# Tile split into four gather, store and transpose units instead of two halves, with dense-tower operands padded to 128 partitions

A Trainium2 kernel in raw Bass, reviewed for correctness before it was run.

## The reference

~~~python
import numpy as np
import jax
import jax.numpy as jnp
def _softmax(x, axis=-1):
    return jax.nn.softmax(x, axis=axis)
def _gelu(x):
    return jax.nn.gelu(x, approximate=True)
def _silu(x):
    return jax.nn.silu(x)
def _sigmoid(x):
    return jax.nn.sigmoid(x)
def _layernorm(x, axis=-1, eps=1e-05):
    m = jnp.mean(x, axis=axis, keepdims=True)
    v = jnp.var(x, axis=axis, keepdims=True)
    return (x - m) / jnp.sqrt(v + eps)
def _scatter_add(tgt, idx, src, axis=0):
    return tgt.at[idx].add(src)
def _segment_sum(src, seg, n):
    return jax.ops.segment_sum(src, seg, n)
kernel_name = 'mk_dlrm_tower_d1_rec_r8_a10dfa'
def setup_inputs(seed: int=0):
    np.random.seed(seed)
    _w = jnp.asarray
    def _rec_inputs():
        import jax
        import jax.numpy as jnp
        _tk = jax.random.key(seed)
        dense_ctx = jax.random.normal(jax.random.fold_in(_tk, 190), (1024, 16), jnp.float32)
        ids = jnp.stack([jax.random.randint(jax.random.fold_in(_tk, 200 + f), (1024,), 0, v, jnp.int32) for f, v in enumerate([12500, 125000, 125000, 12500, 1250, 125000, 1250, 1000, 1000, 12500, 1000, 1000, 12500, 1250, 1000, 1250, 1000, 125000, 1250, 1250, 125000, 1000, 125000, 1250, 1000, 12500, 1000, 1250, 1250, 1250, 1250, 125000])], axis=1)
        tbl_0 = 0.05 * jax.random.normal(jax.random.fold_in(_tk, 500 + 0), (12500, 32), jnp.float32)
        tbl_1 = 0.05 * jax.random.normal(jax.random.fold_in(_tk, 500 + 1), (125000, 32), jnp.float32)
        tbl_2 = 0.05 * jax.random.normal(jax.random.fold_in(_tk, 500 + 2), (125000, 32), jnp.float32)
        tbl_3 = 0.05 * jax.random.normal(jax.random.fold_in(_tk, 500 + 3), (12500, 32), jnp.float32)
        tbl_4 = 0.05 * jax.random.normal(jax.random.fold_in(_tk, 500 + 4), (1250, 32), jnp.float32)
        tbl_5 = 0.05 * jax.random.normal(jax.random.fold_in(_tk, 500 + 5), (125000, 32), jnp.float32)
        tbl_6 = 0.05 * jax.random.normal(jax.random.fold_in(_tk, 500 + 6), (1250, 32), jnp.float32)
        tbl_7 = 0.05 * jax.random.normal(jax.random.fold_in(_tk, 500 + 7), (1000, 32), jnp.float32)
        tbl_8 = 0.05 * jax.random.normal(jax.random.fold_in(_tk, 500 + 8), (1000, 32), jnp.float32)
        tbl_9 = 0.05 * jax.random.normal(jax.random.fold_in(_tk, 500 + 9), (12500, 32), jnp.float32)
        tbl_10 = 0.05 * jax.random.normal(jax.random.fold_in(_tk, 500 + 10), (1000, 32), jnp.float32)
        tbl_11 = 0.05 * jax.random.normal(jax.random.fold_in(_tk, 500 + 11), (1000, 32), jnp.float32)
        tbl_12 = 0.05 * jax.random.normal(jax.random.fold_in(_tk, 500 + 12), (12500, 32), jnp.float32)
        tbl_13 = 0.05 * jax.random.normal(jax.random.fold_in(_tk, 500 + 13), (1250, 32), jnp.float32)
        tbl_14 = 0.05 * jax.random.normal(jax.random.fold_in(_tk, 500 + 14), (1000, 32), jnp.float32)
        tbl_15 = 0.05 * jax.random.normal(jax.random.fold_in(_tk, 500 + 15), (1250, 32), jnp.float32)
        tbl_16 = 0.05 * jax.random.normal(jax.random.fold_in(_tk, 500 + 16), (1000, 32), jnp.float32)
        tbl_17 = 0.05 * jax.random.normal(jax.random.fold_in(_tk, 500 + 17), (125000, 32), jnp.float32)
        tbl_18 = 0.05 * jax.random.normal(jax.random.fold_in(_tk, 500 + 18), (1250, 32), jnp.float32)
        tbl_19 = 0.05 * jax.random.normal(jax.random.fold_in(_tk, 500 + 19), (1250, 32), jnp.float32)
        tbl_20 = 0.05 * jax.random.normal(jax.random.fold_in(_tk, 500 + 20), (125000, 32), jnp.float32)
        tbl_21 = 0.05 * jax.random.normal(jax.random.fold_in(_tk, 500 + 21), (1000, 32), jnp.float32)
        tbl_22 = 0.05 * jax.random.normal(jax.random.fold_in(_tk, 500 + 22), (125000, 32), jnp.float32)
        tbl_23 = 0.05 * jax.random.normal(jax.random.fold_in(_tk, 500 + 23), (1250, 32), jnp.float32)
        tbl_24 = 0.05 * jax.random.normal(jax.random.fold_in(_tk, 500 + 24), (1000, 32), jnp.float32)
        tbl_25 = 0.05 * jax.random.normal(jax.random.fold_in(_tk, 500 + 25), (12500, 32), jnp.float32)
        tbl_26 = 0.05 * jax.random.normal(jax.random.fold_in(_tk, 500 + 26), (1000, 32), jnp.float32)
        tbl_27 = 0.05 * jax.random.normal(jax.random.fold_in(_tk, 500 + 27), (1250, 32), jnp.float32)
        tbl_28 = 0.05 * jax.random.normal(jax.random.fold_in(_tk, 500 + 28), (1250, 32), jnp.float32)
        tbl_29 = 0.05 * jax.random.normal(jax.random.fold_in(_tk, 500 + 29), (1250, 32), jnp.float32)
        tbl_30 = 0.05 * jax.random.normal(jax.random.fold_in(_tk, 500 + 30), (1250, 32), jnp.float32)
        tbl_31 = 0.05 * jax.random.normal(jax.random.fold_in(_tk, 500 + 31), (125000, 32), jnp.float32)
        _rk = jax.random.fold_in(_tk, 7)
        W_top1 = 0.0606339 * jax.random.normal(jax.random.fold_in(_tk, 801), (272, 512), jnp.float32)
        W_top2 = 0.0441942 * jax.random.normal(jax.random.fold_in(_tk, 802), (512, 256), jnp.float32)
        W_top3 = 0.0625 * jax.random.normal(jax.random.fold_in(_tk, 803), (256, 1), jnp.float32)
        b_top1 = jnp.zeros((512,), jnp.float32)
        b_top2 = jnp.zeros((256,), jnp.float32)
        return (dense_ctx, ids, tbl_0, tbl_1, tbl_2, tbl_3, tbl_4, tbl_5, tbl_6, tbl_7, tbl_8, tbl_9, tbl_10, tbl_11, tbl_12, tbl_13, tbl_14, tbl_15, tbl_16, tbl_17, tbl_18, tbl_19, tbl_20, tbl_21, tbl_22, tbl_23, tbl_24, tbl_25, tbl_26, tbl_27, tbl_28, tbl_29, tbl_30, tbl_31, W_top1, b_top1, W_top2, b_top2, W_top3)
    dense_ctx, ids, tbl_0, tbl_1, tbl_2, tbl_3, tbl_4, tbl_5, tbl_6, tbl_7, tbl_8, tbl_9, tbl_10, tbl_11, tbl_12, tbl_13, tbl_14, tbl_15, tbl_16, tbl_17, tbl_18, tbl_19, tbl_20, tbl_21, tbl_22, tbl_23, tbl_24, tbl_25, tbl_26, tbl_27, tbl_28, tbl_29, tbl_30, tbl_31, W_top1, b_top1, W_top2, b_top2, W_top3 = _rec_inputs()
    def _L0_rec_setup():
        import jax, jax.numpy as jnp
        import numpy as np
        B, N, K = (256, 32, 32)
        CIN_SIZE = [128, 128]
        key = jax.random.key(seed)
        k1, k2, k3 = jax.random.split(key, 3)
        inputs = jax.random.normal(k1, (B, N, K), dtype=jnp.float32)
        W0 = jax.random.normal(k2, (N * N, CIN_SIZE[0]), dtype=jnp.float32) * 0.04
        W1 = jax.random.normal(k3, (N * CIN_SIZE[0], CIN_SIZE[1]), dtype=jnp.float32) * 0.02
        return {'inputs': inputs, 'W0': W0, 'W1': W1}
    _L0_rec_all = _L0_rec_setup()
    _L0_rec_in = {k: v for k, v in _L0_rec_all.items() if k in ('W0', 'W1')}
    del _L0_rec_all
    return {'dense_ctx': dense_ctx, 'ids': ids, 'tbl_0': tbl_0, 'tbl_1': tbl_1, 'tbl_2': tbl_2, 'tbl_3': tbl_3, 'tbl_4': tbl_4, 'tbl_5': tbl_5, 'tbl_6': tbl_6, 'tbl_7': tbl_7, 'tbl_8': tbl_8, 'tbl_9': tbl_9, 'tbl_10': tbl_10, 'tbl_11': tbl_11, 'tbl_12': tbl_12, 'tbl_13': tbl_13, 'tbl_14': tbl_14, 'tbl_15': tbl_15, 'tbl_16': tbl_16, 'tbl_17': tbl_17, 'tbl_18': tbl_18, 'tbl_19': tbl_19, 'tbl_20': tbl_20, 'tbl_21': tbl_21, 'tbl_22': tbl_22, 'tbl_23': tbl_23, 'tbl_24': tbl_24, 'tbl_25': tbl_25, 'tbl_26': tbl_26, 'tbl_27': tbl_27, 'tbl_28': tbl_28, 'tbl_29': tbl_29, 'tbl_30': tbl_30, 'tbl_31': tbl_31, 'W_top1': W_top1, 'b_top1': b_top1, 'W_top2': W_top2, 'b_top2': b_top2, 'W_top3': W_top3, 'L0_rec_W0': _L0_rec_in['W0'], 'L0_rec_W1': _L0_rec_in['W1']}
def reference(dense_ctx, ids, tbl_0, tbl_1, tbl_2, tbl_3, tbl_4, tbl_5, tbl_6, tbl_7, tbl_8, tbl_9, tbl_10, tbl_11, tbl_12, tbl_13, tbl_14, tbl_15, tbl_16, tbl_17, tbl_18, tbl_19, tbl_20, tbl_21, tbl_22, tbl_23, tbl_24, tbl_25, tbl_26, tbl_27, tbl_28, tbl_29, tbl_30, tbl_31, W_top1, b_top1, W_top2, b_top2, W_top3, L0_rec_W0, L0_rec_W1):
    import jax
    import jax.numpy as jnp
    def _L0_rec_ref(inputs, W0, W1):
        import jax, jax.numpy as jnp
        import numpy as np
        B, N, K = (256, 32, 32)
        CIN_SIZE = [128, 128]
        b, n, k = inputs.shape
        x = inputs
        res = []
        for W in (W0, W1):
            prev = x.shape[1]
            z = jnp.einsum('bhd,bmd->bhmd', inputs, x).reshape(b, n * prev, k)
            x = jnp.einsum('bpd,pj->bjd', z, W)
            res.append(x)
        out = jnp.sum(jnp.concatenate(res, axis=1), axis=-1)
        return out
    e = jnp.stack([tbl_0[ids[:, 0]], tbl_1[ids[:, 1]], tbl_2[ids[:, 2]], tbl_3[ids[:, 3]], tbl_4[ids[:, 4]], tbl_5[ids[:, 5]], tbl_6[ids[:, 6]], tbl_7[ids[:, 7]], tbl_8[ids[:, 8]], tbl_9[ids[:, 9]], tbl_10[ids[:, 10]], tbl_11[ids[:, 11]], tbl_12[ids[:, 12]], tbl_13[ids[:, 13]], tbl_14[ids[:, 14]], tbl_15[ids[:, 15]], tbl_16[ids[:, 16]], tbl_17[ids[:, 17]], tbl_18[ids[:, 18]], tbl_19[ids[:, 19]], tbl_20[ids[:, 20]], tbl_21[ids[:, 21]], tbl_22[ids[:, 22]], tbl_23[ids[:, 23]], tbl_24[ids[:, 24]], tbl_25[ids[:, 25]], tbl_26[ids[:, 26]], tbl_27[ids[:, 27]], tbl_28[ids[:, 28]], tbl_29[ids[:, 29]], tbl_30[ids[:, 30]], tbl_31[ids[:, 31]]], axis=1)
    z = _L0_rec_ref(e, L0_rec_W0, L0_rec_W1)
    z = z.reshape(z.shape[0], -1)
    h = jnp.concatenate([z, dense_ctx], axis=1)
    h = jnp.maximum(h @ W_top1 + b_top1, 0.0)
    h = jnp.maximum(h @ W_top2 + b_top2, 0.0)
    y = h @ W_top3
    return y
_drawn_inputs = setup_inputs
def setup_inputs(seed=0):
    import zlib
    import numpy as np
    out = dict(_drawn_inputs(seed))
    spreads = {'b_top1': (0.0, 0.1), 'b_top2': (0.0, 0.1)}
    factors = {'tbl_0': 4.61,
     'tbl_1': 4.969,
     'tbl_2': 4.815,
     'tbl_3': 5.208,
     'tbl_4': 4.885,
     'tbl_5': 4.97,
     'tbl_6': 4.971,
     'tbl_7': 5.186,
     'tbl_8': 5.024,
     'tbl_9': 4.932,
     'tbl_10': 4.631,
     'tbl_11': 5.052,
     'tbl_12': 5.215,
     'tbl_13': 4.79,
     'tbl_14': 4.898,
     'tbl_15': 4.766,
     'tbl_16': 5.259,
     'tbl_17': 5.055,
     'tbl_18': 5.463,
     'tbl_19': 5.092,
     'tbl_20': 4.78,
     'tbl_21': 4.988,
     'tbl_22': 5.023,
     'tbl_23': 5.026,
     'tbl_24': 5.037,
     'tbl_25': 4.935,
     'tbl_26': 4.587,
     'tbl_27': 5.153,
     'tbl_28': 5.121,
     'tbl_29': 5.042,
     'tbl_30': 4.735,
     'tbl_31': 4.638,
     'L0_rec_W1': 8.0}
    for name, (base, spread) in spreads.items():
        noise = np.random.default_rng([zlib.crc32(name.encode()), seed]).standard_normal(out[name].shape)
        drawn = base * np.exp(spread * noise) if base else spread * noise
        out[name] = jnp.asarray(drawn.astype(out[name].dtype))
    for name, factor in factors.items():
        out[name] = (out[name] * factor).astype(out[name].dtype)
    return out
~~~

## The kernel before

This version passed the check below.

~~~python
import concourse.bass as bass
from concourse import mybir
from contextlib import ExitStack
import itertools
F32 = mybir.dt.float32
F32R = mybir.dt.float32r
I32 = mybir.dt.int32
ALU = mybir.AluOpType
ACT = mybir.ActivationFunctionType
AX = mybir.AxisListType
P = 128
N_FIELDS = 32
DIM = 32
SHIFTS = 4
NQ = 4
DUPS = 16
ROWS = N_FIELDS + DUPS
def factors(h, s, t):
    a, b = t // 2, t % 2
    return (h + 4 - 4 * a) % N_FIELDS, (h + 4 + s + 8 * b) % N_FIELDS
def dlrm_cin_tower(nc, dense_t, ids, bases, table, w_top1, vec_in, w_top2, w0_pairs, w0_rest, w1, scratch, out):
    F, D, J = N_FIELDS, DIM, P
    B = out.shape[0]
    ND, H1, H2 = dense_t.shape[0], w_top1.shape[1], w_top2.shape[1]
    TILES = B // P
    BANK = 512
    CHUNKS = P * D // BANK
    TOTAL = TILES * CHUNKS
    PAIRS = TOTAL // 2
    COLS = P * D
    BC = BANK // D
    GU = BC // NQ
    KT1 = 2
    N1, N2 = H1 // P, H2 // P
    WHOLE = 2
    SPLIT = SHIFTS - WHOLE
    RING = 5
    ZB = 3
    RUN = COLS // NQ
    HALVES = 2
    HG = P // NQ // HALVES
    EARLY = 1
    RING16 = 4
    GROUP = 4
    LEAD = 6
    ctx = ExitStack()
    with ctx:
        def sb(name, shape, dt=F32):
            return ctx.enter_context(nc.sbuf_tensor(name, shape, dt))
        def ps(name, shape):
            return ctx.enter_context(nc.psum_tensor(name, shape, F32))
        def sem(name):
            return ctx.enter_context(nc.semaphore(name))
        ident = sb("ident", [P, P])
        idc = sb("idc", [P, TILES, P // NQ], I32)
        base = sb("base", [P, 1], I32)
        rows = sb("rows", [P, TILES, P // NQ], I32)
        w0f = sb("w0f", [P, SHIFTS, J])
        w0h = sb("w0h", [P, SPLIT, J], F32R)
        w0l = sb("w0l", [P, SPLIT, J], F32R)
        w16m = sb("w16m", [3 * F, 2, J], F32R)
        w1s = sb("w1s", [P, F, J])
        wt1 = sb("wt1", [P, KT1, H1])
        wt1d = sb("wt1d", [ND, H1])
        wt2 = sb("wt2", [P, N1, H2])
        dT = sb("dT", [ND, B])
        vec = sb("vec", [P, N1 + 2 * N2])
        emb = [sb(f"emb{i}", [P, P // NQ, D]) for i in range(2)]
        eblk = sb("eblk", [P, P // NQ, NQ, F])
        fac = [sb(f"fac{i}", [P, SHIFTS, BANK]) for i in range(RING)]
        b16 = [sb(f"b16{i}", [F, 2, BANK]) for i in range(RING16)]
        z = [sb(f"z{i}", [P, WHOLE, BANK]) for i in range(ZB)]
        zh = [sb(f"zh{i}", [P, SPLIT, BANK], F32R) for i in range(2)]
        zl = [sb(f"zl{i}", [P, SPLIT, BANK], F32R) for i in range(2)]
        z16 = sb("z16", [F, BANK])
        z16p = [sb(f"z16p{i}", [3 * F, BANK], F32R) for i in range(2)]
        x1 = [sb(f"x1{i}", [P, BC, D]) for i in range(3)]
        x1t = [sb(f"x1t{i}", [P, GU, P]) for i in range(2)]
        G = sb("G", [P, F, P])
        zf = sb("zf", [P, KT1, B])
        h1 = sb("h1", [P, N1, P])
        h2 = sb("h2", [P, N2, P])
        y = [sb(f"y{i}", [1, P]) for i in range(2)]
        XO = [ps(f"XO{i}", [P, BANK]) for i in range(2)]
        U0 = ps("U0", [P, BANK])
        U1 = ps("U1", [P, BANK])
        ZS = ps("ZS", [P, SPLIT, BANK])
        WA = ps("WA", [P, BANK])
        M = ps("M", [P, N1, P])
        const_s = sem("const_s")
        table_loaded = sem("table_loaded")
        ids_loaded = sem("ids_loaded")
        w0_loaded = sem("w0_loaded")
        w1_loaded = sem("w1_loaded")
        tower_loaded = sem("tower_loaded")
        prep = sem("prep")
        eblk_zero = sem("eblk_zero")
        rows_made = sem("rows_made")
        gathered = [[sem(f"gathered{i}{j}") for j in range(HALVES)] for i in range(2)]
        stored = [sem(f"stored{j}") for j in range(HALVES)]
        et_made = sem("et_made")
        eblk_made = sem("eblk_made")
        loaded = [sem(f"loaded{i}") for i in range(RING)]
        loaded16 = [sem(f"loaded16{i}") for i in range(RING16)]
        z_done = sem("z_done")
        zs_done = sem("zs_done")
        z16_done = sem("z16_done")
        zh_done = sem("zh_done")
        zl_done = sem("zl_done")
        z16h_done = sem("z16h_done")
        z16l_done = sem("z16l_done")
        x1_made = sem("x1_made")
        x1_kept = sem("x1_kept")
        xt_made = sem("xt_made")
        xt_kept = sem("xt_kept")
        g_made = sem("g_made")
        g_kept = sem("g_kept")
        summed = sem("summed")
        x2_made = sem("x2_made")
        x2_kept = sem("x2_kept")
        l1_made = sem("l1_made")
        l1_kept = sem("l1_kept")
        l2_made = sem("l2_made")
        l2_kept = sem("l2_kept")
        y_made = sem("y_made")
        y_kept = sem("y_kept")
        y_stored = [sem(f"y_stored{i}") for i in range(2)]
        def wait(eng, s, value):
            if value > 0:
                eng.wait_ge(s, value)
        LOADS = 16 * SHIFTS
        STORES = 16 * 2
        X2_AT, L1_AT, L2_AT, Y_AT = 10, 11, 13, 14
        LAST = CHUNKS * (TILES - 1) + Y_AT + 1
        def place(n, start=0):
            half, s = divmod(n, NQ)
            at = start + P // NQ * s + BC * half
            return slice(at, at + BC)
        def tile_at(i, lag):
            k, n = divmod(i - lag, CHUNKS)
            return k if n == 0 and 0 <= k < TILES else None
        block = ctx.enter_context(nc.Block())
        @block.sync
        def _(eng):
            eng.dma_start(idc[:, :, :], ids).then_inc(ids_loaded, 16)
            eng.dma_start(base[:, :], bases).then_inc(ids_loaded, 16)
            eng.dma_start(z[0][:, 0, :].rearrange("p (t j) -> p t j", j=J), w0_pairs[0]).then_inc(w0_loaded, 16)
            eng.dma_start(z[1][:, 0, :].rearrange("p (t j) -> p t j", j=J), w0_pairs[1]).then_inc(w0_loaded, 16)
            eng.dma_start(z[0][0:F, 1, 0:2 * J].rearrange("p (x j) -> p x j", j=J), w0_rest[0]).then_inc(w0_loaded, 16)
            eng.dma_start(z[1][0:F, 1, 0:2 * J].rearrange("p (x j) -> p x j", j=J), w0_rest[1]).then_inc(w0_loaded, 16)
            eng.dma_start(w1s[:, :, :], w1.rearrange("(h m) j -> m h j", m=P)).then_inc(w1_loaded, 16)
            eng.dma_start(wt1[:, :, :], w_top1[0:KT1 * P, :].rearrange("(t p) n -> p t n", p=P)).then_inc(tower_loaded, 16)
            eng.dma_start(wt1d[:, :], w_top1[KT1 * P:KT1 * P + ND, :]).then_inc(tower_loaded, 16)
            eng.dma_start(wt2[:, :, :], w_top2.rearrange("(t p) n -> p t n", p=P)).then_inc(tower_loaded, 16)
            eng.dma_start(vec[:, :], vec_in).then_inc(tower_loaded, 16)
            eng.dma_start(dT[:, :], dense_t).then_inc(tower_loaded, 16)
            def store(k, half):
                par = k % 2
                eng.wait_ge(gathered[par][half], 16 * HG * (k // 2 + 1))
                for row, n in ((0, P), (F, NQ * DUPS)):
                    dst = bass.AP(scratch.tensor, scratch.offset + (k * ROWS + row) * COLS + BANK * half,
                                  [[RUN, n], [1, BANK]])
                    eng.dma_start(dst, emb[par][0:n, HG * half:HG * half + HG, :].rearrange("p g d -> p (g d)"))\
                       .then_inc(stored[half], 16)
            def load(k, n):
                i = CHUNKS * k + n
                half, s = divmod(n, NQ)
                at = scratch.offset + k * ROWS * COLS + RUN * s + BANK * half
                if s == 0:
                    eng.wait_ge(stored[half], STORES * (k + 1))
                wait(eng, zs_done, i - RING + 1)
                for a in range(2):
                    eng.dma_start(fac[i % RING][:, a, :],
                                  bass.AP(scratch.tensor, at + (4 - 4 * a) * COLS, [[COLS, F], [0, 4], [1, BANK]]))\
                       .then_inc(loaded[i % RING], 16)
                for b in range(2):
                    eng.dma_start(fac[i % RING][:, 2 + b, :],
                                  bass.AP(scratch.tensor, at + (4 + 8 * b) * COLS, [[COLS, F], [COLS, 4], [1, BANK]]))\
                       .then_inc(loaded[i % RING], 16)
                if n % 2 == 0:
                    p = i // 2
                    wait(eng, z16_done, p - RING16 + 1)
                    for side in range(2):
                        eng.dma_start(b16[p % RING16][:, side, :],
                                      bass.AP(scratch.tensor, at + side * (F // 2) * COLS,
                                              [[COLS, F // 2], [RUN, 2], [1, BANK]])).then_inc(loaded16[p % RING16], 16)
            def result(k):
                eng.wait_ge(y_kept, k + 1)
                eng.dma_start(out[P * k:P * k + P, :].rearrange("b o -> o b"), y[k % 2][:, :]).then_inc(y_stored[k % 2], 16)
            store(0, 0)
            for i in range(TOTAL):
                k, n = divmod(i, CHUNKS)
                load(k, n)
                if i + EARLY < TOTAL and (i + EARLY) % NQ == 0:
                    j = (i + EARLY) // NQ
                    store(j // HALVES, j % HALVES)
                if n == 0 and k > 2:
                    result(k - 3)
            result(TILES - 3)
            result(TILES - 2)
            result(TILES - 1)
            for par in range(2):
                eng.wait_ge(y_stored[par], 16 * (TILES // 2))
        @block.gpsimd
        def _(eng):
            eng.memset(ident[:, :], 0.0).then_inc(const_s, 1)
            eng.wait_ge(const_s, 1)
            eng.affine_select(out=ident[:, :], in_=ident[:, :], compare_op=ALU.not_equal, fill=1.0,
                              base=0, pattern=[[-1, P]], channel_multiplier=1).then_inc(const_s, 1)
            eng.wait_ge(rows_made, 1)
            for k in range(TILES):
                par = k % 2
                for half in range(HALVES):
                    if k > 1:
                        eng.wait_ge(stored[half], STORES * (k - 1))
                        eng.wait_ge(et_made, HALVES * (k - 2) + half + 1)
                    for g in range(HG * half, HG * half + HG):
                        if g % GROUP == 0:
                            wait(eng, zs_done, CHUNKS * (k - 1) + g // GROUP - LEAD)
                        eng.indirect_dma_start(emb[par][:, g, :], None, table,
                                               bass.IndirectOffsetOnAxis(rows[:, k, g:g + 1], 0))\
                           .then_inc(gathered[par][half], 16)
        @block.scalar
        def _(eng):
            def copy(dst, src):
                return eng.activation(dst, src, ACT.Copy)
            def z_high(i):
                eng.wait_ge(zs_done, i + 1)
                wait(eng, x1_made, i - 1)
                copy(zh[i % 2][:, :, :], ZS[:, :, :]).then_inc(zh_done, 1)
            def z16_high(p):
                eng.wait_ge(z16_done, p + 1)
                wait(eng, x1_made, 2 * p - 2)
                for q in range(2):
                    copy(z16p[p % 2][F * q:F * q + F, :], z16[:, :]).then_inc(z16h_done, 1)
            def x1_copy(i):
                eng.wait_ge(x1_made, i + 1)
                wait(eng, xt_made, i - 2)
                wait(eng, summed, i - 2)
                copy(x1[i % 3][:, :, :], XO[i % 2][:, :].rearrange("p (b d) -> p b d", d=D)).then_inc(x1_kept, 1)
            def xt_copy(i):
                eng.wait_ge(xt_made, i + 1)
                wait(eng, g_made, i - 1)
                copy(x1t[i % 2][:, :, :], U0[:, :].rearrange("p (u m) -> p u m", m=P)).then_inc(xt_kept, 1)
            def eblk_copy(k, half, part):
                if part == 0:
                    eng.wait_ge(et_made, HALVES * k + half + 1)
                    wait(eng, g_made, CHUNKS * (k - 1) + NQ * half + NQ)
                for v in (2 * part, 2 * part + 1):
                    r = slice(F * v, F * v + F)
                    copy(eblk[r, 16 * half:16 * half + 16, v, :].rearrange("p (g s) h -> p g s h", s=NQ),
                         WA[r, :].rearrange("p (g h s) -> p g s h", g=NQ, s=NQ)).then_inc(eblk_made, 1)
            def g_copy(i):
                k, n = divmod(i, CHUNKS)
                eng.wait_ge(g_made, i + 1)
                if n == 0:
                    wait(eng, x2_made, k)
                copy(G[:, :, place(n)], U1[:, :].rearrange("p (b h) -> p h b", h=F)).then_inc(g_kept, 1)
            def x2_copy(k):
                eng.wait_ge(x2_made, k + 1)
                copy(zf[:, 1, P * k:P * k + P], WA[:, 0:P]).then_inc(x2_kept, 1)
            def hidden1(k):
                eng.wait_ge(l1_made, k + 1)
                wait(eng, l2_made, k)
                for a in range(N1):
                    eng.activation(h1[:, a, :], M[:, a, :], ACT.Relu, bias=vec[:, a:a + 1]).then_inc(l1_kept, 1)
            def hidden2(k):
                eng.wait_ge(l2_made, k + 1)
                wait(eng, y_made, k)
                for a in range(N2):
                    eng.activation(h2[:, a, :], M[:, a, :], ACT.Relu, bias=vec[:, N1 + a:N1 + a + 1]).then_inc(l2_kept, 1)
            def y_copy(k):
                eng.wait_ge(y_made, k + 1)
                wait(eng, y_stored[k % 2], 16 * (k // 2))
                copy(y[k % 2][:, :], M[0:1, 0, :]).then_inc(y_kept, 1)
            eng.wait_ge(const_s, 2)
            copy(h2[:, 0, 0:1], ident[:, 0:1]).then_inc(table_loaded, 1)
            eng.wait_ge(table_loaded, 1)
            eng.wait_ge(tower_loaded, 16 * 5)
            eng.wait_ge(eblk_zero, 1)
            for i in range(-1, LAST + 1):
                if 0 <= i - 1 < TOTAL:
                    x1_copy(i - 1)
                if 0 <= i - 2 < TOTAL:
                    xt_copy(i - 2)
                if 0 <= i - 3 < TOTAL:
                    g_copy(i - 3)
                if 0 <= i + 1 < TOTAL:
                    z_high(i + 1)
                    if (i + 1) % 2 == 0:
                        z16_high((i + 1) // 2)
                for part in range(2):
                    j = i - part
                    if 0 <= j < TOTAL and j % NQ == 0:
                        eblk_copy(*divmod(j // NQ, HALVES), part)
                if tile_at(i, X2_AT + 1) is not None:
                    x2_copy(tile_at(i, X2_AT + 1))
                if tile_at(i, L1_AT + 1) is not None:
                    hidden1(tile_at(i, L1_AT + 1))
                if tile_at(i, L2_AT + 1) is not None:
                    hidden2(tile_at(i, L2_AT + 1))
                if tile_at(i, Y_AT + 1) is not None:
                    y_copy(tile_at(i, Y_AT + 1))
        @block.vector
        def _(eng):
            eng.wait_ge(ids_loaded, 16 * 2)
            ids_flat = idc[:, :, :].rearrange("p k g -> p (k g)")
            every = bass.AP(base[:, :].tensor, base[:, :].offset, [list(base[:, :].ap[0]), [0, TILES * P // NQ]])
            eng.tensor_tensor(rows[:, :, :].rearrange("p k g -> p (k g)"), ids_flat, every, ALU.add).then_inc(rows_made, 1)
            eng.memset(eblk[:, :, :, :], 0.0).then_inc(eblk_zero, 1)
            eng.wait_ge(w0_loaded, 16 * 4)
            rest, other = (z[q][0:F, 1, 0:2 * J].rearrange("p (x j) -> p x j", j=J) for q in range(2))
            eng.tensor_tensor(w0f[:, :, :].rearrange("p t j -> p (t j)"), z[0][:, 0, :], z[1][:, 0, :], ALU.add).then_inc(prep, 1)
            eng.tensor_tensor(rest, rest, other, ALU.add).then_inc(prep, 1)
            eng.wait_ge(prep, 2)
            eng.tensor_copy(w0h[:, :, :], w0f[:, WHOLE:, :]).then_inc(prep, 1)
            eng.tensor_copy(w16m[0:F, :, :], rest).then_inc(prep, 1)
            eng.tensor_copy(w16m[2 * F:3 * F, :, :], rest).then_inc(prep, 1)
            eng.wait_ge(prep, 5)
            eng.tensor_tensor(w0l[:, :, :], w0f[:, WHOLE:, :], w0h[:, :, :].bitcast(F32), ALU.subtract).then_inc(prep, 1)
            eng.tensor_tensor(w16m[F:2 * F, :, :], rest, w16m[0:F, :, :].bitcast(F32), ALU.subtract).then_inc(prep, 1)
            eng.wait_ge(prep, 7)
            def products(i):
                s = i % RING
                eng.wait_ge(loaded[s], LOADS * (i // RING + 1))
                wait(eng, x1_made, i - ZB + 1)
                f = fac[s][:, :, :]
                equal = bass.AP(f.tensor, f.offset, [list(f.ap[0]), [0, 2], [1, BANK]])
                eng.tensor_tensor(z[i % ZB][:, :, :], equal, fac[s][:, 2:4, :], ALU.mult).then_inc(z_done, 1)
            def products_split(i):
                s = i % RING
                f = fac[s][:, :, :]
                wait(eng, zl_done, i)
                equal = bass.AP(f.tensor, f.offset + BANK, [list(f.ap[0]), [0, 2], [1, BANK]])
                eng.tensor_tensor(ZS[:, :, :], equal, fac[s][:, 2:4, :], ALU.mult).then_inc(zs_done, 1)
            def products16(p):
                eng.wait_ge(loaded16[p % RING16], 16 * 2 * (p // RING16 + 1))
                wait(eng, z16h_done, 2 * p)
                wait(eng, z16l_done, p)
                eng.tensor_tensor(z16[:, :], b16[p % RING16][:, 0, :], b16[p % RING16][:, 1, :], ALU.mult).then_inc(z16_done, 1)
            def z_low(i):
                eng.wait_ge(zh_done, i + 1)
                wait(eng, x1_made, i - 1)
                eng.tensor_tensor(zl[i % 2][:, :, :], ZS[:, :, :], zh[i % 2][:, :, :].bitcast(F32), ALU.subtract)\
                   .then_inc(zl_done, 1)
            def z16_low(p):
                eng.wait_ge(z16h_done, 2 * p + 2)
                zp = z16p[p % 2]
                eng.tensor_tensor(zp[2 * F:3 * F, :], z16[:, :], zp[0:F, :].bitcast(F32), ALU.subtract).then_inc(z16l_done, 1)
            def sum_d(i):
                eng.wait_ge(x1_kept, i + 1)
                k, n = divmod(i, CHUNKS)
                eng.tensor_reduce(zf[:, 0, place(n, P * k)], x1[i % 3][:, :, :], AX.X, ALU.add).then_inc(summed, 1)
            for i in range(-2, TOTAL + 2):
                if i + 2 < TOTAL:
                    products(i + 2)
                if 0 <= i + 1 < TOTAL:
                    z_low(i + 1)
                    if (i + 1) % 2 == 0:
                        z16_low((i + 1) // 2)
                if i + 2 < TOTAL:
                    products_split(i + 2)
                    if (i + 2) % 2 == 0:
                        products16((i + 2) // 2)
                if i - 2 >= 0:
                    sum_d(i - 2)
        @block.tensor
        def _(eng):
            def products(i):
                zb, b, o = z[i % ZB], i % 2, XO[i % 2][:, :]
                wait(eng, x1_kept, i - 1)
                eng.wait_ge(z_done, i + 1)
                for t in range(WHOLE):
                    eng.matmul(o, w0f[:, t, :], zb[:, t, :], start=(t == 0), stop=False)
                eng.wait_ge(zh_done, i + 1)
                for t in range(SPLIT):
                    eng.matmul(o, w0h[:, t, :], zh[b][:, t, :], start=(WHOLE == 0 and t == 0), stop=False)
                    eng.matmul(o, w0l[:, t, :], zh[b][:, t, :], start=False, stop=False)
                eng.wait_ge(zl_done, i + 1)
                for t in range(SPLIT):
                    eng.matmul(o, w0h[:, t, :], zl[b][:, t, :], start=False, stop=False)
                eng.wait_ge(z16l_done, i // 2 + 1)
                eng.matmul(o, w16m[:, i % 2, :], z16p[i // 2 % 2][:, :], start=False, stop=True).then_inc(x1_made, 1)
            def transposes(i):
                eng.wait_ge(x1_kept, i + 1)
                wait(eng, xt_kept, i)
                flat = x1[i % 3][:, :, :].rearrange("p b d -> p (b d)")
                for u in range(GU):
                    t = eng.transpose(U0[:, P * u:P * u + P], flat[:, P * u:P * u + P], ident[:, :])
                t.then_inc(xt_made, 1)
            def emb_transposes(k, half):
                eng.wait_ge(gathered[k % 2][half], 16 * HG * (k // 2 + 1))
                wait(eng, eblk_made, NQ * (HALVES * k + half))
                wait(eng, x2_kept, k if half else k - 1)
                for q in range(NQ):
                    g = HG * half + NQ * q
                    t = eng.transpose(WA[:, P * q:P * q + P], emb[k % 2][:, g:g + NQ, :].rearrange("p g d -> p (g d)"), ident[:, :])
                t.then_inc(et_made, 1)
            def g_products(i):
                k, n = divmod(i, CHUNKS)
                half, s = divmod(n, NQ)
                eng.wait_ge(xt_kept, i + 1)
                wait(eng, g_kept, i)
                if s == 0:
                    eng.wait_ge(eblk_made, NQ * (HALVES * k + half + 1))
                for u in range(GU):
                    m = eng.matmul(U1[:, P * u:P * u + P], x1t[i % 2][:, u, :],
                                   eblk[:, 16 * half + NQ * u + s, :, :].rearrange("p v h -> p (v h)"), start=True, stop=True)
                m.then_inc(g_made, 1)
            def x2_products(k):
                eng.wait_ge(g_kept, CHUNKS * (k + 1))
                wait(eng, x2_kept, k)
                wait(eng, eblk_made, min(NQ * (HALVES * (k + 1) + 1), NQ * HALVES * TILES))
                for h in range(F):
                    m = eng.matmul(WA[:, 0:P], w1s[:, h, :], G[:, h, :], start=(h == 0), stop=(h == F - 1))
                m.then_inc(x2_made, 1)
            def hidden1(k):
                rows = slice(P * k, P * k + P)
                eng.wait_ge(x2_kept, k + 1)
                eng.wait_ge(summed, CHUNKS * (k + 1))
                wait(eng, y_kept, k)
                for a in range(N1):
                    cols = slice(P * a, P * a + P)
                    for c in range(KT1):
                        eng.matmul(M[:, a, :], wt1[:, c, cols], zf[:, c, rows], start=(c == 0), stop=False)
                    m = eng.matmul(M[:, a, :], wt1d[:, cols], dT[:, rows], start=False, stop=True)
                m.then_inc(l1_made, 1)
            def hidden2(k):
                eng.wait_ge(l1_kept, N1 * (k + 1))
                for a in range(N2):
                    cols = slice(P * a, P * a + P)
                    for c in range(N1):
                        m = eng.matmul(M[:, a, :], wt2[:, c, cols], h1[:, c, :], start=(c == 0), stop=(c == N1 - 1))
                m.then_inc(l2_made, 1)
            def result(k):
                eng.wait_ge(l2_kept, N2 * (k + 1))
                for a in range(N2):
                    w = N1 + N2 + a
                    m = eng.matmul(M[0:1, 0, :], vec[:, w:w + 1], h2[:, a, :], start=(a == 0), stop=(a == N2 - 1))
                m.then_inc(y_made, 1)
            eng.wait_ge(const_s, 2)
            eng.wait_ge(prep, 7)
            eng.wait_ge(w1_loaded, 16)
            eng.wait_ge(tower_loaded, 16 * 5)
            for i in range(LAST):
                if i < TOTAL:
                    products(i)
                if i < TOTAL and i % NQ == 0:
                    emb_transposes(*divmod(i // NQ, HALVES))
                if 0 <= i - 1 < TOTAL:
                    transposes(i - 1)
                if 0 <= i - 2 < TOTAL:
                    g_products(i - 2)
                if tile_at(i, X2_AT) is not None:
                    x2_products(tile_at(i, X2_AT))
                if tile_at(i, L1_AT) is not None:
                    hidden1(tile_at(i, L1_AT))
                if tile_at(i, L2_AT) is not None:
                    hidden2(tile_at(i, L2_AT))
                if tile_at(i, Y_AT) is not None:
                    result(tile_at(i, Y_AT))
def kernel(**inputs):
    import numpy as np
    import concourse.bacc as bacc
    from concourse.bass_utils import run_bass_kernel_spmd
    F, D = N_FIELDS, DIM
    ids = np.asarray(inputs["ids"])
    batch = ids.shape[0]
    w0 = np.asarray(inputs["L0_rec_W0"])
    n_out = w0.shape[1]
    first = np.zeros((2, P, SHIFTS, n_out), w0.dtype)
    for h in range(F):
        for s in range(4):
            for t in range(SHIFTS):
                a, b = factors(h, s, t)
                first[0, 4 * h + s, t] = w0[F * a + b]
                if a != b:
                    first[1, 4 * h + s, t] = w0[F * b + a]
    rest = np.zeros((2, F, 2, n_out), w0.dtype)
    for h in range(F // 2):
        for x in range(2):
            rest[0, 2 * h + x, x] = w0[F * h + h + F // 2]
            rest[1, 2 * h + x, x] = w0[F * (h + F // 2) + h]
    tiles = ids.reshape(batch // P, NQ, P // NQ, F).transpose(3, 1, 0, 2).reshape(P, batch // P, P // NQ)
    tables = [np.asarray(inputs[f"tbl_{f}"]) for f in range(F)]
    starts = [0] + list(itertools.accumulate(len(t) for t in tables))[:F - 1]
    bases = np.repeat(np.array(starts, ids.dtype), NQ).reshape(P, 1)
    vec = np.concatenate([np.asarray(inputs[n]).reshape(-1, P) for n in ("b_top1", "b_top2", "W_top3")]).T
    laid = {"dense_t": np.asarray(inputs["dense_ctx"]).T, "ids": tiles, "W_top1": inputs["W_top1"], "vec": vec,
            "W_top2": inputs["W_top2"], "W0_pairs": first, "W0_rest": rest, "W1": inputs["L0_rec_W1"],
            "bases": bases, "table": np.concatenate(tables)}
    nc = bacc.Bacc("TRN2", target_bir_lowering=False, num_devices=1)
    arrays, aps = {}, {}
    for name, value in laid.items():
        a = np.ascontiguousarray(value)
        arrays[f"in_{name}"] = a
        aps[name] = nc.dram_tensor(f"in_{name}", a.shape, mybir.dt.from_np(a.dtype), kind="ExternalInput").ap()
    scratch = nc.dram_tensor("scratch", (batch // P, ROWS, P * D), F32).ap()
    out = nc.dram_tensor("out_y", (batch, 1), F32, kind="ExternalOutput").ap()
    dlrm_cin_tower(nc, aps["dense_t"], aps["ids"], aps["bases"], aps["table"], aps["W_top1"], aps["vec"],
                   aps["W_top2"], aps["W0_pairs"], aps["W0_rest"], aps["W1"], scratch, out)
    r = run_bass_kernel_spmd(nc, [arrays], core_ids=[0])
    return r.results[0]["out_y"]
~~~

## The change

The change splits each 128-row tile into four units rather than two halves, so gathering, storing and the block-diagonal embedding operand move in smaller steps. Scratch rows are laid out so that each 512-element chunk is contiguous, and the chunk-to-batch mapping follows through the G copy, the sum over d and the matmuls. The dense input and its weight slice are zero-padded to full 128-partition operands, and the last-layer weight is zero-padded to 128 columns. The embedding transposes and the first half of their copies also move one trip later, the transposes directly behind the products of the next chunk.

~~~diff
--- before.py
+++ after.py
@@ -29,17 +29,19 @@
     PAIRS = TOTAL // 2
     COLS = P * D
     BC = BANK // D
     GU = BC // NQ
+    UNITS = 4
+    PER = CHUNKS // UNITS
+    UG = P // NQ // UNITS
+    WIDTH = UG // NQ
+    URUN = UG * D
     KT1 = 2
     N1, N2 = H1 // P, H2 // P
     WHOLE = 2
     SPLIT = SHIFTS - WHOLE
     RING = 5
     ZB = 3
-    RUN = COLS // NQ
-    HALVES = 2
-    HG = P // NQ // HALVES
     EARLY = 1
     RING16 = 4
     GROUP = 4
     LEAD = 6
@@ -60,12 +62,13 @@
         w0l = sb("w0l", [P, SPLIT, J], F32R)
         w16m = sb("w16m", [3 * F, 2, J], F32R)
         w1s = sb("w1s", [P, F, J])
         wt1 = sb("wt1", [P, KT1, H1])
-        wt1d = sb("wt1d", [ND, H1])
+        wt1d = sb("wt1d", [P, H1])
         wt2 = sb("wt2", [P, N1, H2])
-        dT = sb("dT", [ND, B])
+        dT = sb("dT", [P, B])
         vec = sb("vec", [P, N1 + 2 * N2])
+        wt3 = sb("wt3", [P, N2, P])
         emb = [sb(f"emb{i}", [P, P // NQ, D]) for i in range(2)]
         eblk = sb("eblk", [P, P // NQ, NQ, F])
         fac = [sb(f"fac{i}", [P, SHIFTS, BANK]) for i in range(RING)]
         b16 = [sb(f"b16{i}", [F, 2, BANK]) for i in range(RING16)]
@@ -94,11 +97,13 @@
         w1_loaded = sem("w1_loaded")
         tower_loaded = sem("tower_loaded")
         prep = sem("prep")
         eblk_zero = sem("eblk_zero")
+        tower_zero = sem("tower_zero")
+        wt3_made = sem("wt3_made")
         rows_made = sem("rows_made")
-        gathered = [[sem(f"gathered{i}{j}") for j in range(HALVES)] for i in range(2)]
-        stored = [sem(f"stored{j}") for j in range(HALVES)]
+        gathered = [[sem(f"gathered{i}{j}") for j in range(UNITS)] for i in range(2)]
+        stored = [sem(f"stored{j}") for j in range(UNITS)]
         et_made = sem("et_made")
         eblk_made = sem("eblk_made")
         loaded = [sem(f"loaded{i}") for i in range(RING)]
         loaded16 = [sem(f"loaded16{i}") for i in range(RING16)]
@@ -131,12 +136,11 @@
         LOADS = 16 * SHIFTS
         STORES = 16 * 2
         X2_AT, L1_AT, L2_AT, Y_AT = 10, 11, 13, 14
         LAST = CHUNKS * (TILES - 1) + Y_AT + 1
-        def place(n, start=0):
-            half, s = divmod(n, NQ)
-            at = start + P // NQ * s + BC * half
-            return slice(at, at + BC)
+        def chunk_at(n):
+            unit, x = divmod(n, PER)
+            return slice(PER * x, PER * x + PER), slice(UG * unit, UG * unit + UG)
         def tile_at(i, lag):
             k, n = divmod(i - lag, CHUNKS)
             return k if n == 0 and 0 <= k < TILES else None
         block = ctx.enter_context(nc.Block())
@@ -149,26 +153,26 @@
             eng.dma_start(z[0][0:F, 1, 0:2 * J].rearrange("p (x j) -> p x j", j=J), w0_rest[0]).then_inc(w0_loaded, 16)
             eng.dma_start(z[1][0:F, 1, 0:2 * J].rearrange("p (x j) -> p x j", j=J), w0_rest[1]).then_inc(w0_loaded, 16)
             eng.dma_start(w1s[:, :, :], w1.rearrange("(h m) j -> m h j", m=P)).then_inc(w1_loaded, 16)
             eng.dma_start(wt1[:, :, :], w_top1[0:KT1 * P, :].rearrange("(t p) n -> p t n", p=P)).then_inc(tower_loaded, 16)
-            eng.dma_start(wt1d[:, :], w_top1[KT1 * P:KT1 * P + ND, :]).then_inc(tower_loaded, 16)
             eng.dma_start(wt2[:, :, :], w_top2.rearrange("(t p) n -> p t n", p=P)).then_inc(tower_loaded, 16)
             eng.dma_start(vec[:, :], vec_in).then_inc(tower_loaded, 16)
-            eng.dma_start(dT[:, :], dense_t).then_inc(tower_loaded, 16)
-            def store(k, half):
+            eng.wait_ge(tower_zero, 3)
+            eng.dma_start(wt1d[0:ND, :], w_top1[KT1 * P:KT1 * P + ND, :]).then_inc(tower_loaded, 16)
+            eng.dma_start(dT[0:ND, :], dense_t).then_inc(tower_loaded, 16)
+            def store(k, unit):
                 par = k % 2
-                eng.wait_ge(gathered[par][half], 16 * HG * (k // 2 + 1))
-                for row, n in ((0, P), (F, NQ * DUPS)):
-                    dst = bass.AP(scratch.tensor, scratch.offset + (k * ROWS + row) * COLS + BANK * half,
-                                  [[RUN, n], [1, BANK]])
-                    eng.dma_start(dst, emb[par][0:n, HG * half:HG * half + HG, :].rearrange("p g d -> p (g d)"))\
-                       .then_inc(stored[half], 16)
+                eng.wait_ge(gathered[par][unit], 16 * UG * (k // 2 + 1))
+                for row, n in ((0, F), (F, DUPS)):
+                    dst = bass.AP(scratch.tensor, scratch.offset + (k * ROWS + row) * COLS + NQ * URUN * unit,
+                                  [[COLS, n], [URUN, NQ], [1, URUN]])
+                    eng.dma_start(dst, emb[par][0:NQ * n, UG * unit:UG * unit + UG, :].rearrange("p g d -> p (g d)"))\
+                       .then_inc(stored[unit], 16)
             def load(k, n):
                 i = CHUNKS * k + n
-                half, s = divmod(n, NQ)
-                at = scratch.offset + k * ROWS * COLS + RUN * s + BANK * half
-                if s == 0:
-                    eng.wait_ge(stored[half], STORES * (k + 1))
+                at = scratch.offset + k * ROWS * COLS + BANK * n
+                if n % PER == 0:
+                    eng.wait_ge(stored[n // PER], STORES * (k + 1))
                 wait(eng, zs_done, i - RING + 1)
                 for a in range(2):
                     eng.dma_start(fac[i % RING][:, a, :],
                                   bass.AP(scratch.tensor, at + (4 - 4 * a) * COLS, [[COLS, F], [0, 4], [1, BANK]]))\
@@ -182,19 +186,18 @@
                     wait(eng, z16_done, p - RING16 + 1)
                     for side in range(2):
                         eng.dma_start(b16[p % RING16][:, side, :],
                                       bass.AP(scratch.tensor, at + side * (F // 2) * COLS,
-                                              [[COLS, F // 2], [RUN, 2], [1, BANK]])).then_inc(loaded16[p % RING16], 16)
+                                              [[COLS, F // 2], [BANK, 2], [1, BANK]])).then_inc(loaded16[p % RING16], 16)
             def result(k):
                 eng.wait_ge(y_kept, k + 1)
                 eng.dma_start(out[P * k:P * k + P, :].rearrange("b o -> o b"), y[k % 2][:, :]).then_inc(y_stored[k % 2], 16)
             store(0, 0)
             for i in range(TOTAL):
                 k, n = divmod(i, CHUNKS)
                 load(k, n)
-                if i + EARLY < TOTAL and (i + EARLY) % NQ == 0:
-                    j = (i + EARLY) // NQ
-                    store(j // HALVES, j % HALVES)
+                if i + EARLY < TOTAL and (i + EARLY) % PER == 0:
+                    store(*divmod((i + EARLY) // PER, UNITS))
                 if n == 0 and k > 2:
                     result(k - 3)
             result(TILES - 3)
             result(TILES - 2)
@@ -209,18 +212,18 @@
                               base=0, pattern=[[-1, P]], channel_multiplier=1).then_inc(const_s, 1)
             eng.wait_ge(rows_made, 1)
             for k in range(TILES):
                 par = k % 2
-                for half in range(HALVES):
+                for unit in range(UNITS):
                     if k > 1:
-                        eng.wait_ge(stored[half], STORES * (k - 1))
-                        eng.wait_ge(et_made, HALVES * (k - 2) + half + 1)
-                    for g in range(HG * half, HG * half + HG):
+                        eng.wait_ge(stored[unit], STORES * (k - 1))
+                        eng.wait_ge(et_made, UNITS * (k - 2) + unit + 1)
+                    for g in range(UG * unit, UG * unit + UG):
                         if g % GROUP == 0:
                             wait(eng, zs_done, CHUNKS * (k - 1) + g // GROUP - LEAD)
                         eng.indirect_dma_start(emb[par][:, g, :], None, table,
                                                bass.IndirectOffsetOnAxis(rows[:, k, g:g + 1], 0))\
-                           .then_inc(gathered[par][half], 16)
+                           .then_inc(gathered[par][unit], 16)
         @block.scalar
         def _(eng):
             def copy(dst, src):
                 return eng.activation(dst, src, ACT.Copy)
@@ -241,22 +244,24 @@
             def xt_copy(i):
                 eng.wait_ge(xt_made, i + 1)
                 wait(eng, g_made, i - 1)
                 copy(x1t[i % 2][:, :, :], U0[:, :].rearrange("p (u m) -> p u m", m=P)).then_inc(xt_kept, 1)
-            def eblk_copy(k, half, part):
-                if part == 0:
-                    eng.wait_ge(et_made, HALVES * k + half + 1)
-                    wait(eng, g_made, CHUNKS * (k - 1) + NQ * half + NQ)
-                for v in (2 * part, 2 * part + 1):
+            def eblk_copy(k, unit):
+                eng.wait_ge(et_made, UNITS * k + unit + 1)
+                wait(eng, g_made, CHUNKS * (k - 1) + PER * (unit + 1))
+                many = WIDTH * NQ
+                for v in range(NQ):
                     r = slice(F * v, F * v + F)
-                    copy(eblk[r, 16 * half:16 * half + 16, v, :].rearrange("p (g s) h -> p g s h", s=NQ),
-                         WA[r, :].rearrange("p (g h s) -> p g s h", g=NQ, s=NQ)).then_inc(eblk_made, 1)
+                    copy(eblk[r, many * unit:many * unit + many, v, :].rearrange("p (g s) h -> p g s h", s=NQ),
+                         WA[r, 0:WIDTH * P].rearrange("p (g h s) -> p g s h", g=WIDTH, s=NQ)).then_inc(eblk_made, 1)
             def g_copy(i):
                 k, n = divmod(i, CHUNKS)
                 eng.wait_ge(g_made, i + 1)
                 if n == 0:
                     wait(eng, x2_made, k)
-                copy(G[:, :, place(n)], U1[:, :].rearrange("p (b h) -> p h b", h=F)).then_inc(g_kept, 1)
+                s, g = chunk_at(n)
+                copy(G[:, :, :].rearrange("p h (s b) -> p h s b", s=NQ)[:, :, s, g],
+                     U1[:, :].rearrange("p (s b h) -> p h s b", s=PER, h=F)).then_inc(g_kept, 1)
             def x2_copy(k):
                 eng.wait_ge(x2_made, k + 1)
                 copy(zf[:, 1, P * k:P * k + P], WA[:, 0:P]).then_inc(x2_kept, 1)
             def hidden1(k):
@@ -276,8 +281,9 @@
             eng.wait_ge(const_s, 2)
             copy(h2[:, 0, 0:1], ident[:, 0:1]).then_inc(table_loaded, 1)
             eng.wait_ge(table_loaded, 1)
             eng.wait_ge(tower_loaded, 16 * 5)
+            copy(wt3[:, :, 0], vec[:, N1 + N2:]).then_inc(wt3_made, 1)
             eng.wait_ge(eblk_zero, 1)
             for i in range(-1, LAST + 1):
                 if 0 <= i - 1 < TOTAL:
                     x1_copy(i - 1)
@@ -288,12 +294,10 @@
                 if 0 <= i + 1 < TOTAL:
                     z_high(i + 1)
                     if (i + 1) % 2 == 0:
                         z16_high((i + 1) // 2)
-                for part in range(2):
-                    j = i - part
-                    if 0 <= j < TOTAL and j % NQ == 0:
-                        eblk_copy(*divmod(j // NQ, HALVES), part)
+                if 0 <= i - 1 < TOTAL and (i - 1) % PER == 0:
+                    eblk_copy(*divmod((i - 1) // PER, UNITS))
                 if tile_at(i, X2_AT + 1) is not None:
                     x2_copy(tile_at(i, X2_AT + 1))
                 if tile_at(i, L1_AT + 1) is not None:
                     hidden1(tile_at(i, L1_AT + 1))
@@ -306,8 +310,10 @@
             eng.wait_ge(ids_loaded, 16 * 2)
             ids_flat = idc[:, :, :].rearrange("p k g -> p (k g)")
             every = bass.AP(base[:, :].tensor, base[:, :].offset, [list(base[:, :].ap[0]), [0, TILES * P // NQ]])
             eng.tensor_tensor(rows[:, :, :].rearrange("p k g -> p (k g)"), ids_flat, every, ALU.add).then_inc(rows_made, 1)
+            for part in (wt1d[:, :], dT[:, :], wt3[:, :, :]):
+                eng.memset(part, 0.0).then_inc(tower_zero, 1)
             eng.memset(eblk[:, :, :, :], 0.0).then_inc(eblk_zero, 1)
             eng.wait_ge(w0_loaded, 16 * 4)
             rest, other = (z[q][0:F, 1, 0:2 * J].rearrange("p (x j) -> p x j", j=J) for q in range(2))
             eng.tensor_tensor(w0f[:, :, :].rearrange("p t j -> p (t j)"), z[0][:, 0, :], z[1][:, 0, :], ALU.add).then_inc(prep, 1)
@@ -349,9 +355,11 @@
                 eng.tensor_tensor(zp[2 * F:3 * F, :], z16[:, :], zp[0:F, :].bitcast(F32), ALU.subtract).then_inc(z16l_done, 1)
             def sum_d(i):
                 eng.wait_ge(x1_kept, i + 1)
                 k, n = divmod(i, CHUNKS)
-                eng.tensor_reduce(zf[:, 0, place(n, P * k)], x1[i % 3][:, :, :], AX.X, ALU.add).then_inc(summed, 1)
+                s, g = chunk_at(n)
+                eng.tensor_reduce(zf[:, 0, P * k:P * k + P].rearrange("p (s b) -> p s b", s=NQ)[:, s, g],
+                                  x1[i % 3][:, :, :].rearrange("p (s b) d -> p s b d", s=PER), AX.X, ALU.add).then_inc(summed, 1)
             for i in range(-2, TOTAL + 2):
                 if i + 2 < TOTAL:
                     products(i + 2)
                 if 0 <= i + 1 < TOTAL:
@@ -387,31 +395,33 @@
                 flat = x1[i % 3][:, :, :].rearrange("p b d -> p (b d)")
                 for u in range(GU):
                     t = eng.transpose(U0[:, P * u:P * u + P], flat[:, P * u:P * u + P], ident[:, :])
                 t.then_inc(xt_made, 1)
-            def emb_transposes(k, half):
-                eng.wait_ge(gathered[k % 2][half], 16 * HG * (k // 2 + 1))
-                wait(eng, eblk_made, NQ * (HALVES * k + half))
-                wait(eng, x2_kept, k if half else k - 1)
-                for q in range(NQ):
-                    g = HG * half + NQ * q
+            def emb_transposes(k, unit):
+                eng.wait_ge(gathered[k % 2][unit], 16 * UG * (k // 2 + 1))
+                wait(eng, eblk_made, NQ * (UNITS * k + unit))
+                wait(eng, x2_kept, k if unit else k - 1)
+                for q in range(WIDTH):
+                    g = UG * unit + NQ * q
                     t = eng.transpose(WA[:, P * q:P * q + P], emb[k % 2][:, g:g + NQ, :].rearrange("p g d -> p (g d)"), ident[:, :])
                 t.then_inc(et_made, 1)
             def g_products(i):
                 k, n = divmod(i, CHUNKS)
-                half, s = divmod(n, NQ)
+                unit, x = divmod(n, PER)
                 eng.wait_ge(xt_kept, i + 1)
                 wait(eng, g_kept, i)
-                if s == 0:
-                    eng.wait_ge(eblk_made, NQ * (HALVES * k + half + 1))
+                if x == 0:
+                    eng.wait_ge(eblk_made, NQ * (UNITS * k + unit + 1))
                 for u in range(GU):
+                    s, g = divmod(u, WIDTH)
+                    at = NQ * (WIDTH * unit + g) + PER * x + s
                     m = eng.matmul(U1[:, P * u:P * u + P], x1t[i % 2][:, u, :],
-                                   eblk[:, 16 * half + NQ * u + s, :, :].rearrange("p v h -> p (v h)"), start=True, stop=True)
+                                   eblk[:, at, :, :].rearrange("p v h -> p (v h)"), start=True, stop=True)
                 m.then_inc(g_made, 1)
             def x2_products(k):
                 eng.wait_ge(g_kept, CHUNKS * (k + 1))
                 wait(eng, x2_kept, k)
-                wait(eng, eblk_made, min(NQ * (HALVES * (k + 1) + 1), NQ * HALVES * TILES))
+                wait(eng, eblk_made, min(NQ * (UNITS * (k + 1) + 1), NQ * UNITS * TILES))
                 for h in range(F):
                     m = eng.matmul(WA[:, 0:P], w1s[:, h, :], G[:, h, :], start=(h == 0), stop=(h == F - 1))
                 m.then_inc(x2_made, 1)
             def hidden1(k):
@@ -433,21 +443,21 @@
                         m = eng.matmul(M[:, a, :], wt2[:, c, cols], h1[:, c, :], start=(c == 0), stop=(c == N1 - 1))
                 m.then_inc(l2_made, 1)
             def result(k):
                 eng.wait_ge(l2_kept, N2 * (k + 1))
+                eng.wait_ge(wt3_made, 1)
                 for a in range(N2):
-                    w = N1 + N2 + a
-                    m = eng.matmul(M[0:1, 0, :], vec[:, w:w + 1], h2[:, a, :], start=(a == 0), stop=(a == N2 - 1))
+                    m = eng.matmul(M[:, 0, :], wt3[:, a, :], h2[:, a, :], start=(a == 0), stop=(a == N2 - 1))
                 m.then_inc(y_made, 1)
             eng.wait_ge(const_s, 2)
             eng.wait_ge(prep, 7)
             eng.wait_ge(w1_loaded, 16)
             eng.wait_ge(tower_loaded, 16 * 5)
             for i in range(LAST):
                 if i < TOTAL:
                     products(i)
-                if i < TOTAL and i % NQ == 0:
-                    emb_transposes(*divmod(i // NQ, HALVES))
+                if 0 <= i - 1 < TOTAL and (i - 1) % PER == 0:
+                    emb_transposes(*divmod((i - 1) // PER, UNITS))
                 if 0 <= i - 1 < TOTAL:
                     transposes(i - 1)
                 if 0 <= i - 2 < TOTAL:
                     g_products(i - 2)
~~~

## The check

The check is the build for the chip, then a run in the instruction-level simulator with its race detector on. The run must end, and the outputs must be finite and agree with the reference within bounds. The ways it can end:

A. it passes
B. a data race: two accesses to the same memory (SBUF, PSUM or DRAM) that nothing orders, a PSUM bank conflict among them
C. a semaphore race: a wait that different increments can meet, or an increment or clear that is not ordered with a wait and can change what the wait sees
D. deadlock or hang: instructions wait on each other for ever, whether the build finds the cycle, the simulator stops, or the run times out
E. NaN or inf turns up in an output or on the way
F. wrong values: finite, but they differ from the reference by more than the check allows
G. a read of memory that was never written or still holds another tile's data, or an access out of bounds
H. the build refuses the kernel: no space, an operand or instruction that the hardware rules do not allow, or a check of the builder such as low-precision accumulation
I. the chip stops the program with an error

## The review, before the run

Constants: TILES=8, CHUNKS=8, TOTAL=64, UNITS=4, PER=2, UG=8, WIDTH=2, URUN=256.

**Schedule around WA (least trusted).** WA is one PSUM bank. It is shared by `emb_transposes`, read by `eblk_copy`, and by `x2_products`, read by `x2_copy`.
- PE now runs `emb_transposes` when `(i - 1) % PER == 0`, on odd trips. ACT runs `eblk_copy` under the same condition.
- `x2_products(k)` is at PE trip 8k+10. `x2_copy(k)` is at ACT trip 8k+11, because `tile_at(i, X2_AT + 1)` uses lag 11.
- At trip 11, (i-1)//2 = 5, so both engines handle (k, unit) = (1, 1).
- PE trip 11 runs `products(11)`, then `emb_transposes(1, 1)`. Its line `wait(eng, x2_kept, k if unit else k-1)` needs x2_kept ≥ 1. Only `x2_copy(0)` supplies that.
- ACT trip 11 reaches `eblk_copy(1, 1)` first, which needs et_made ≥ 4·1+1+1 = 6. `x2_copy(0)` comes after it in the same loop body.
- et_made stands at 5 after `emb_transposes(1, 0)`. The sixth increment is the one PE is holding back.

So ACT waits for PE's et_made=6, PE waits for ACT's x2_kept=1, and ACT's own stream puts the needed copy behind the wait. Each stream waits in program order, so nothing can pass.

The old schedule avoided this. `emb_transposes(1, 1)` was at trip 12 and its copies at ACT trips 12 and 13, after `x2_copy(0)` at trip 11.

**Does the run reach trip 11?**
- `emb_transposes(1, 0)` at trip 9 needs x2_kept ≥ 0 and eblk_made ≥ 16, supplied by ACT trip 7.
- `x2_products(0)` needs g_kept ≥ 8 (ACT trip 10) and eblk_made ≥ 20 (ACT trip 9).
- `g_copy(8)` needs x2_made ≥ 1, met by PE trip 10.
- `products(11)` needs `z_high(11)` from ACT trip 10. Nothing stops earlier.

**Gathers and stores.** Eight gathers of 16 per unit match `16 * UG * (k // 2 + 1)`. Two stores per unit match STORES=32. At trip 2j-1 sync waits for unit j, whose gathers need zs_done ≥ 2j-13, already reached. Safe.

**Scratch layout.** A row holds unit·1024 + s·256 + g·32 + d. Chunk n at 512n lies inside unit n//2. `[BANK, 2]` in the b16 load takes chunks n and n+1 of the same unit. The 2-D against 3-D DMA shapes match in element count, and the old loads already did this. Safe.

**Block operand.** eblk index 8·unit+4q+s matches `at` in `g_products`, with u = 2(s-2x)+q. `g_copy` and `sum_d` place s in 2x..2x+1 and g in 8·unit..+7, matching the chunk order. Values would be right.

**eblk reuse.** `g_made >= CHUNKS * (k - 1) + PER * (unit + 1)` covers both earlier readers of the unit. Safe.

**Tower padding.** Three memsets raise tower_zero to 3 before the wt1d and dT loads. Five loads still make 80. The wt3 copy on ACT follows its memset through tower_zero and then tower_loaded; PE waits for wt3_made. Writing all of `M[:, 0, :]` is protected by l2_kept, and row 0 carries the answer. No unwritten reads.

**Space.** wt3 adds 1 KiB per partition; the total is about 191 KiB, below the roughly 208 KiB usable that the Trainium skill's "SBUF — State Buffer" page gives. PSUM stays at eight banks.

**Operand rules.** ACT copies use three free dimensions, as an existing copy did. `tensor_reduce` still reduces the innermost axis.

Chances: A 2%, B 1%, C 1%, D 93%, E 0%, F 1%, G 0%, H 2%, I 0%.

Forecast: D.

## The result

The version deadlocked.

~~~text
DeadlockException: Deadlock detected!
simulate(): machine quiescent with 9 timeline(s) still parked — deadlock:
  core 0 I-1674: parked on SemWait { wait: SyncWait { sync_type: semaphore, id: 123, ant_name: Some("et_made"), wait_mode: sem_ge_imm, wait_value: Some(6), wait_reg: None }, receive_overhead_ns: 4 }
  core 0 I-222: parked on SemWait { wait: SyncWait { sync_type: semaphore, id: 135, ant_name: Some("zs_done"), wait_mode: sem_ge_imm, wait_value: Some(15), wait_reg: None }, receive_overhead_ns: 0 }
  core 0 I-2880: parked on SemWait { wait: SyncWait { sync_type: semaphore, id: 137, ant_name: Some("zh_done"), wait_mode: sem_ge_imm, wait_value: Some(14), wait_reg: None }, receive_overhead_ns: 11 }
  core 0 I-3882: parked on DeviceAcquire { device: Engine { engine: PE, component: WAIT_STAGE }, role: OTHER, parts: DeviceParts { mask: 65535, mode: 0 } }
  core 0 I-3882: parked on SemWait { wait: SyncWait { sync_type: semaphore, id: 149, ant_name: Some("x2_kept"), wait_mode: sem_ge_imm, wait_value: Some(1), wait_reg: None }, receive_overhead_ns: 29 }
  core 0 I-3883: parked on DeviceAcquire { device: Engine { engine: PE, component: WAIT_STAGE }, role: OTHER, parts: DeviceParts { mask: 65535, mode: 0 } }
  core 0 I-3885: parked on DeviceAcquire { device: Engine { engine: PE, component: WAIT_STAGE }, role: OTHER, parts: DeviceParts { mask: 65535, mode: 0 } }
  core 0 I-961: parked on SemWait { wait: SyncWait { sync_type: semaphore, id: 123, ant_name: Some("et_made"), wait_mode: sem_ge_imm, wait_value: Some(6), wait_reg: None }, receive_overhead_ns: 8 }
  Core 0: PE waits for ACT, ACT waits for PE.
  Core 0: PE is stuck at I-3882 (Matmult, kernel.py:405): x2_kept (Sem149) is 0 and must be >= 1. ACT I-1680 (Activation, kernel.py:229) would add 1, but comes 5 instructions after I-1674, where ACT is stuck; 7 more instructions would add to it.
  Core 0: ACT is stuck at I-1674 (EventSemaphore, just before kernel.py:229): et_made (Sem123) is 5 and must be >= 6. PE I-3883 (Matmult, kernel.py:405) would add 1, but comes 1 instruction after I-3882, where PE is stuck; 26 more instructions would add to it.
  Core 0: PL is stuck at I-961 (EventSemaphore, just before kernel.py:223): et_made (Sem123) is 5 and must be >= 6. PE I-3883 (Matmult, kernel.py:405) would add 1, but comes 1 instruction after I-3882, where PE is stuck; 26 more instructions would add to it.
[cut]
~~~

## The repair

A later version passed the same check. Against the failing version:

~~~diff
--- before.py
+++ after.py
@@ -295,10 +295,10 @@
                     z_high(i + 1)
                     if (i + 1) % 2 == 0:
                         z16_high((i + 1) // 2)
+                if tile_at(i, X2_AT + 1) is not None:
+                    x2_copy(tile_at(i, X2_AT + 1))
                 if 0 <= i - 1 < TOTAL and (i - 1) % PER == 0:
                     eblk_copy(*divmod((i - 1) // PER, UNITS))
-                if tile_at(i, X2_AT + 1) is not None:
-                    x2_copy(tile_at(i, X2_AT + 1))
                 if tile_at(i, L1_AT + 1) is not None:
                     hidden1(tile_at(i, L1_AT + 1))
                 if tile_at(i, L2_AT + 1) is not None:
~~~

## Why

The fault is an order of calls on ACT that no longer fits PE's order. It involves the PSUM bank `WA` and two semaphores, `et_made` and `x2_kept`.

**PE.** `emb_transposes` now runs when `(i - 1) % PER == 0`, with PER=2 and UNITS=4. Trip 11 gives (11-1)//2 = 5, so (k, unit) = (1, 1). Its line `wait(eng, x2_kept, k if unit else k - 1)` asks for `x2_kept` ≥ 1. The increment of `et_made` sits on the last transpose after that wait.

**ACT.** `tile_at(i, X2_AT + 1)` has lag 11, so `x2_copy(0)` also falls in trip 11. In the loop body, `eblk_copy` stands before `x2_copy`. At trip 11 it is `eblk_copy(1, 1)`, whose `eng.wait_ge(et_made, UNITS * k + unit + 1)` asks for 6.

Placed in code order:

1. ACT's stream has the wait for `et_made` ≥ 6, then `x2_copy(0)`, which would raise `x2_kept` to 1.
2. PE's stream has the wait for `x2_kept` ≥ 1, then the transpose that would raise `et_made` to 6.

Each engine's release lies behind its own wait. `et_made` stands at 5: four units of tile 0 plus `emb_transposes(1, 0)` at trip 9. `x2_kept` is still 0.

The tool says the same: "ACT I-1680 (Activation, kernel.py:229) would add 1, but comes 5 instructions after I-1674, where ACT is stuck". For PE it names I-3883, one instruction after I-3882. Its counts fit too: 5 + 1 + 26 = 32 = UNITS × TILES for `et_made`, and 1 + 7 = 8 tiles for `x2_kept`.

The other semaphore waits printed as parked follow from this pair:

- GpSimd's `et_made` ≥ 6 is UNITS·(3-2)+1+1, the reuse wait for tile 3, unit 1.
- `zh_done` ≥ 14 is `z_low(13)`. It needs `z_high(13)`, which belongs to ACT's trip 12.
- `zs_done` ≥ 15 fits sync's `load(19)`: 19-5+1. `products_split(14)`, which would supply it, comes behind `z_low(13)` in Vector's stream.

The version before had the same order in ACT's body, but its transposes of tile 1, half 1 ran at PE trip 12. ACT's first copies for them were at trip 12, after `x2_copy(0)` at trip 11. The new unit length and the one-trip delay put both uses into one trip.

**The repair.** It moves the two `x2_copy` lines above `eblk_copy`; nothing else changes. At trip 11 ACT now meets `x2_copy(0)` before `eblk_copy(1, 1)`, and `x2_copy(0)` needs only `x2_made` ≥ 1. PE raised that in `x2_products(0)` at trip 10. `x2_kept` becomes 1, PE runs the transposes, `et_made` becomes 6, and `eblk_copy(1, 1)` goes on.

The meeting recurs for every tile but the last. `x2_copy(k)` is at ACT trip 8k+11. `emb_transposes(k+1, 1)` is at PE trip 2·(4(k+1)+1)+1 = 8k+11. The swap settles all seven.

This cures the fault and does not silence the check. The PE wait is still there, and it is needed: the transposes of a unit write columns 0 to 255 of `WA`, and `x2_copy` reads columns 0 to 127.

The scratch layout, chunk mapping, tower padding and `wt3` are untouched by the repair and have no part in the deadlock. The later version passed with them as they were.

The evidence does not settle whether another schedule, such as a later transpose of unit 1, would have passed as well; that is not run.

## On a chip

The kernel would hang on a chip too, because the two waits are unsatisfiable in the program itself. This rests on the code's order within each stream and on the Trainium skill's "Debugging Trainium Hangs" page, which names an unsatisfiable set of semaphore waits as a cause of kernel hangs; it was not run on a chip.

## The review in hindsight

The forecast was right, and it named the pair of waits that the tool reported. The deciding step put both engines on the same trip: "At trip 11, (i-1)//2 = 5, so both engines handle (k, unit) = (1, 1)." It then read ACT's loop body in order: "`x2_copy(0)` comes after it in the same loop body." With `et_made` at 5 and 6 required, and `x2_kept` ≥ 1 required, the cycle was closed with numbers that the simulator later printed.

Two further steps made it firm. It compared the old schedule, where the transposes fell at trip 12. It also checked that the run reaches trip 11, by counting `eblk_made` ≥ 16 and ≥ 20, `g_kept` ≥ 8 and `x2_made` ≥ 1. The parts it called safe are those that the repair left untouched.

## What to carry to other kernels

When a change moves one user of a shared PSUM bank to another loop trip, recount the trip of every other user of that bank on each engine. Where two of them land on the same trip, compare the order of the calls in the consumer engine's body with the producer's order. The copy that frees the bank must stand before the copy that waits for the bank's next contents. An order that was harmless while the two fell on different trips can deadlock once they meet.
